# A change to a kernel

A Trainium2 kernel in raw Bass. Each change is traced through the code before it is run; then its result is given, and at the end why.

## The inputs

From the reference program:

~~~python
kernel_name = 'mk_gnn_resnorm_d2_gnn_r32_1cd0ec'
~~~

The reference program's inputs, by name, type and shape:

~~~text
x: float32 [3125, 128]
src: int32 [100000]
dst: int32 [100000]
edge_weight: float32 [100000]
L0_gnn_Ws: float32 [2, 128, 128]
L0_gnn_bs: float32 [2, 128]
L0_gnn_Wn: float32 [2, 128, 128]
L0_gnn_bn: float32 [2, 128]
L0_gnn_Wa: float32 [2, 256]
L0_gnn_ba: float32 [2]
L0_gnn_gamma: float32 [2, 128]
L0_gnn_beta: float32 [2, 128]
L1_gnn_kernel: float32 [128, 128]
L1_gnn_bias: float32 [128]
~~~

## The kernel

This version passes the check below. Parts that the changes do not touch are left out, as marked.

~~~python
from contextlib import ExitStack
import concourse.bass as bass
from concourse import mybir
ALU = mybir.AluOpType
ACT = mybir.ActivationFunctionType
AX = mybir.AxisListType
F32 = mybir.dt.float32
F16 = mybir.dt.float16
BF16 = mybir.dt.bfloat16
I32 = mybir.dt.int32
I16 = mybir.dt.int16
U8 = mybir.dt.uint8
EPS_NORM = 1e-5
EPS_SCORE = 1e-6
SCALE = float(1 << 15)
BOUND = (60000.0 + 4095.0 / 256) / SCALE
ROUND = float(3 << 22)
def gnn_kernel(nc, x, src, dst, edge_weight, Ws, bs, Wn, bn, Wa, ba, gamma, beta, kernel1, bias1, out):
    N, D = x.shape
    E = src.shape[0]
    L = Ws.shape[0]
    P = 125
    T = N // P
# ... lines 24 to 26 left out
    PER_BANK = 4
    BANKFULS = -(-T // PER_BANK)
    NW = D + 2
    ONE, B = D, D + 1
    WIN = 2
    GW = 25
    KEYS = WIN * T
    COLS = -(-N // (WIN * P))
    GROUPS = -(-N // (WIN * GW))
    SLOTS = 128
    HV = 128
# ... lines 38 to 41 left out
    SPLIT = [(0, 9), (9, 17), (17, 25)]
    CW = COLS * P * WIN
    GC = GW * WIN
    JT = 5
    JC = JT * P
    NJ = T // JT
    READY = [-(-(j + 1) * JC // GC) for j in range(NJ)]
    RING = 4
    def span(q):
        return range(q * PER_BANK, min(T, (q + 1) * PER_BANK))
    CHUNKS = L * NJ
    STEPS = [(c, r) for c in range(NJ) for r in range(T)]
    EARLY = 5 * PER_BANK
    STEPS += [(c, r) for rs in (range(EARLY), range(EARLY, T)) for c in (NJ, NJ + 1) for r in rs]
    STEPS += [(c, r) for c in range(NJ + 2, CHUNKS) for r in range(T)]
# ... lines 57 to 63 stand in the diff
        n = READY[j + 1] - READY[j]
        for k in range(n):
            COUNT_AT[READY[j] + k] = j * T + int((k + 0.5) * 22 / n)
    def pieces_of(q, l):
# ... lines 68 to 70 left out
    PIECES, NODE_AT, PIECE_BANK = [], [], []
# ... lines 72 to 79 left out
    for q, at in ((0, 46), (1, 71), (2, 96)):
        for k, kind in enumerate(pieces_of(q, 1)):
            place(at + 2 * k + (k > 0), (kind, q, 1), 7)
    for q, at in ((3, 119), (5, 146)):
        for k, kind in enumerate(pieces_of(q, 1)):
            for r in (q, q + 1):
                if kind in pieces_of(r, 1):
                    place(at + 2 * k + (k > 0) + r - q, (kind, r, 1), (7, 6, 5, 4)[(2 * k + r - q) % 4])
# ... lines 88 to 96 stand in the diff
    def by_scalar(piece):
        return piece[0] in ("turn", "logit", "last", "parts")
    PIECE_NO = {p: i for i, p in enumerate(PIECES)}
    def copied_count(piece):
        scalar = by_scalar(piece)
        return sum(by_scalar(p) == scalar for p in PIECES[:PIECE_NO[piece] + 1])
    V_PARTS = [(3, "den"), (4, "sums"), (9, "residual"), (10, "stats"), (11, "spread"), (17, "gamma"), (18, "beta")]
    V_OUTER = [(19, "again"), (20, "stats2"), (21, "spread2"), (24, "norm2")]
    S_PARTS = [(7, "gelu"), (15, "norm")]
    def parts_after(n, table, outer=()):
# ... lines 107 to 112 left out
    with ExitStack() as ctx:
        def sb(name, shape, dt=F32):
            return ctx.enter_context(nc.sbuf_tensor(name, shape, dt))
        def sem(name):
            return ctx.enter_context(nc.semaphore(name))
        ps = ctx.enter_context(nc.psum_tensor("ps", [128, 8, 512], F32))
        xs = sb("xs", [P, T, D])
        xa = sb("xa", [128, T * D])
        nb = sb("nb", [128, T * NW])
# ... lines 122 to 125 left out
        wpairs = sb("weight_pairs", [128, COLS * 5 * GW, 2, 2], F16)
        hot = sb("hot", [128, 2 * GW * (HV + KEYS)], F16)
# ... lines 128 to 151 left out
        hcur = sb("hcur", [P, 2, 2, D])
# ... lines 153 to 167 left out
        accT = xa[:, 0:N]
        accum = xa[0:P, 0:T * D].rearrange("p (t d) -> p t d", d=D)
        NB = [a[0:P, 0:T * NW].rearrange("p (t d) -> p t d", d=NW) for a in (nb, nb2)]
        KW = nb[:, 0:2 * KEYS * GW].bitcast(F16).rearrange("q (s w j k) -> q s w j k", s=2, w=GW, j=2)
# ... lines 172 to 178 stand in the diff
        flat = arena[:]
        class Carve:
            def __init__(self):
                self.at = 0
            def __call__(self, parts, n):
# ... lines 184 to 196 left out
        both_e = cut(P, K)
        parts_e = cut(P, K).bitcast(F16).rearrange("p (k j) -> p k j", j=2)
        above = cut(P, (COLS * P + 1) // 2).bitcast(F16)[:, 0:COLS * P]
        rise = cut(P, (T + 2) // 2).bitcast(F16)[:, 0:T + 1]
# ... lines 201 to 207 stand in the diff
        cut = Carve()
        src_i = cut(P, K).bitcast(I32)
        dst_i = cut(P, K).bitcast(I32)
# ... lines 211 to 286 left out
        A_hot = sem("C_onehots_ready")
        A_bank = sem("C_banks_ready")
        A_ev = sem("C_banks_copied")
# ... lines 290 to 296 stand in the diff
        spread2_ok = sem("outer_deviations_ready")
        aggr_ok = sem("means_and_variances_ready")
        root_ok = sem("inverse_roots_ready")
        norm_ok = sem("rows_normalised")
        new_x = sem("features_ready")
        v_chain = sem("vector_chain_of_chunks")
# ... lines 303 to 309 stand in the diff
        C_ev = sem("W_banks_copied")
        C_t = sem("W_transposes_ready")
        C_tev = sem("W_transposes_copied")
        C_h = sem("h_rows_copied")
        C_o = sem("out_products_ready")
        C_add = sem("out_products_added")
# ... lines 316 to 337 left out
        tiles = "(t p) d -> p t d"
        ROWS = ((0, 112), (112, P))
# ... lines 340 to 343 left out
        PART_HALVES = ((0, 8), (8, COLS))
# ... lines 345 to 365 left out
        LAST_G = GROUPS - 5 * LAST
        FREE_A, FREE_AEV = 4, 3
        FREE_B = RING
        FREE_C, FREE_CEV, FREE_T, FREE_TEV, FREE_O, FREE_ADD = 4, 3, 14, 2, 7, 7
        BUILD_BANK = (4, 5, 6)
# ... lines 371 to 378 stand in the diff
                column(i * 2 + 4, 0, 5, 3)
            for s in range(3 + 2 * ((LAST - 3) // 2), LAST):
                column(s, s % 2, 5, 3)
            column(LAST, LAST % 2, LAST_G, 3)
        def behind_items(ks):
# ... lines 384 to 398 left out
        def products_in(ng, g):
            at, found = -1, []
            for kind, a, b in column_items(ng):
                if kind == "build":
                    at = a
# ... lines 404 to 411 left out
        def general_loads(sp, l):
            if l == 0:
                sp.wait_ge(A_ev, 3 * READY[0] + FREE_AEV)
                sp.dma_start(src_i, src.rearrange("(p k) -> p k", k=K)).then_inc(g_in, 16)
# ... lines 416 to 422 stand in the diff
                sp.dma_start(a_table.rearrange("(o n) d -> o (n d)", o=1), ab[0:1, 0:N]).then_inc(tab, 16)
            else:
                wait_units(sp, units_by(L))
                sp.dma_start(h_table.rearrange(tiles, p=P), so[:]).then_inc(tab, 16)
            sp.wait_ge(tab, 32 * (l + 1) if l < L else 32 * L + 16)
        @block.sync
        def _(sp):
            by_k = "(p k) -> p k"
            for r0, r1 in ROWS:
                sp.dma_start(dst_e[r0:r1], dst.rearrange(by_k, k=K)[r0:r1]).then_inc(dst_in, 16)
            for r0, r1 in ((0, 112), (112, P - 1)):
                sp.dma_start(prev_e[1 + r0:1 + r1], dst[0:E - K].rearrange(by_k, k=K)[r0:r1]).then_inc(dst_in, 16)
            for r0, r1 in ROWS:
                sp.dma_start(src_e[r0:r1], src.rearrange(by_k, k=K)[r0:r1]).then_inc(src_in, 16)
            sp.wait_ge(src_in, 32)
            for r0, r1 in ROWS:
                sp.dma_start(xs[r0:r1], x.rearrange(tiles, p=P)[r0:r1]).then_inc(xs_in, 16)
            for r0, r1 in ROWS:
                sp.dma_start(wgt_e[r0:r1], edge_weight.rearrange(by_k, k=K)[r0:r1]).then_inc(wgt_in, 16)
# ... lines 442 to 446 left out
                sp.dma_start(gam[:, l, :], gamma[l].partition_broadcast(P)).then_inc(w_in[1], 16)
                sp.dma_start(bet[:, l, :], beta[l].partition_broadcast(P)).then_inc(w_in[1], 16)
            sp.dma_start(kern[:], kernel1).then_inc(w_in[1], 16)
# ... lines 450 to 462 stand in the diff
            for q in range(BANKFULS):
                t = span(q)
                sp.wait_ge(fin_ok, q + 1)
                for r0, r1 in ROWS:
                    sp.dma_start(out.rearrange(tiles, p=P)[r0:r1, t.start:t.stop, :], so[r0:r1, t.start:t.stop, :]).then_inc(out_ok, 16)
            sp.wait_ge(out_ok, 32 * BANKFULS)
# ... lines 469 to 476 left out
        def _(pool):
# ... lines 478 to 482 left out
            nc.gpsimd.iota(iota16[:], pattern=[[1, HV]], base=0, channel_multiplier=0, allow_small_or_imprecise_dtypes=True).then_inc(reps, 1)
            nc.gpsimd.memset(minus_mid[:], -(KEYS - 1) / 2).then_inc(half_ok, 1)
            nc.gpsimd.memset(minus_half[:], -0.5).then_inc(half_ok, 1)
            nc.gpsimd.memset(limit[:], KEYS * KEYS / 4).then_inc(half_ok, 1)
            pool.wait_ge(z_out, 32)
            pool.wait_ge(bidx_ok, 1)
            for c in range(COLS):
                pool.indirect_dma_start(near_z[:, c, :] if c < NEAR else far_z[:, c - NEAR, :], None, z_words,
                                        bass.IndirectOffsetOnAxis(bidx[:, c:c + 1], 0)).then_inc(near_in if c < NEAR else far_in, 16)
            pool.wait_ge(w_out, 32)
            for c in range(COLS):
                pool.indirect_dma_start(parts_w[:, c, :], None, w_words,
                                        bass.IndirectOffsetOnAxis(bidx[:, c:c + 1], 0)).then_inc(parts_in, 16)
            pool.wait_ge(half_ok, 3)
            fast = is_fast(pool)
            with pool.If(fast == 1):
                k = 0
                for n in range(NSTEPS + 1):
                    parts = parts_after(n, V_PARTS, V_OUTER) if n < NSTEPS else [("spread", CHUNKS - 1), ("spread2", CHUNKS - 1)]
# ... lines 502 to 505 left out
                for q in range(BANKFULS):
                    spread(pool, k + q, q % 2, len(span(q))).then_inc(y_ok, 1)
            with pool.If(fast == 0):
                uses = 0
                for l in range(PASSES):
                    pool.wait_ge(tab, 32 * (l + 1) if l < L else 32 * L + 16)
                    with pool.Fori(0, K) as k:
                        pool.wait_ge(g_idx[l], k * 2 + 2)
                        pool.wait_ge(g_msg[l], k + 1)
                        pool.sem_inc(g_go[l], 1)
                        if l < L:
                            pool.indirect_dma_start(rows, None, node_table, bass.IndirectOffsetOnAxis(gidx, 0)).then_inc(g_rows[l], 16)
                            pool.indirect_dma_start(a_dst, None, a_table, bass.IndirectOffsetOnAxis(aidx, 0)).then_inc(g_rows[l], 16)
                        else:
                            pool.indirect_dma_start(rows[:, 0:D], None, h_table, bass.IndirectOffsetOnAxis(gidx, 0)).then_inc(g_rows[l], 16)
# ... lines 521 to 523 left out
                for q in range(BANKFULS):
                    spread(pool, uses + q, q % 2, len(span(q))).then_inc(y_ok, 1)
        def wait_copied(eng, piece):
            eng.wait_ge(pc_sa if by_scalar(piece) else pc_sv, copied_count(piece))
        def count_group(pe, G):
            slot = G % 2
            pe.wait_ge(A_hot, G + 1)
            for i, (w0, w1) in enumerate(SPLIT):
                pe.wait_ge(A_ev, G * 3 + (i + 1))
                for w in range(w0, w1):
                    last = pe.matmul(ps[:, 4 + i, (w - w0) * KEYS:(w - w0 + 1) * KEYS], HI[:, slot, w, :],
                                     KEY[:, slot, w, :], start=True, stop=True)
                last.then_inc(A_bank, 1)
        def attention_step(pe, n):
            c, r = STEPS[n]
            nbl = NB[c // NJ]
# ... lines 540 to 552 stand in the diff
            for k in range(JT):
                last = pe.matmul(ps[0:P, SUM_BANK[c] + k // 3, (k % 3) * (D + 1):(k % 3 + 1) * (D + 1)],
                                 SC[n % RING][:, k * P:(k + 1) * P], nbl[:, r, 0:D + 1],
                                 start=(r == 0 and k % 3 == 0), stop=False, skip_group_check=True)
            last.then_inc(B_mm, 1)
        def unit(pe, i):
# ... lines 559 to 579 left out
            else:
                c0, c1 = l
# ... lines 582 to 588 left out
        def bank_free(pe, i):
            b = PIECE_BANK[i]
            before = [k for k in range(i) if PIECE_BANK[k] == b]
            if before:
                wait_copied(pe, PIECES[before[-1]])
            elif b in BUILD_BANK:
                pe.wait_ge(A_ev, 3 * GROUPS + FREE_AEV)
        def piece(pe, i):
# ... lines 597 to 599 left out
            if kind == "turn":
                pe.wait_ge(new_x, (l - 1) * NJ + t[-1] // JT + 1)
                for k in t:
                    last = pe.transpose(ps[:, b, (k - t[0]) * P:(k - t[0] + 1) * P], xs[:, k, :], ident[0:P, 0:P])
            elif l:
                wait_copied(pe, ("turn", q, l))
# ... lines 606 to 612 left out
            if kind == "parts":
                if q == 0:
                    pe.wait_ge(parts_in, 16 * COLS)
                c0, c1 = PART_HALVES[q % 2]
# ... lines 617 to 627 left out
            if kind == "self":
                for m, k in enumerate(t[2:]):
                    last = pe.matmul(ps[0:P, b, m * D:(m + 1) * D], xT[:, k * P:(k + 1) * P], wideS[:, l, :], start=True, stop=True)
            if kind == "last":
# ... lines 632 to 644 stand in the diff
                for i, at in enumerate(NODE_AT):
# ... lines 646 to 663 stand in the diff
                for r in span(q):
                    last = pe.transpose(ps[0:P, bank, (r % PER_BANK) * P:(r % PER_BANK + 1) * P],
                                        W[par][:, r, k * P:(k + 1) * P], ident[0:P, 0:P])
                last.then_inc(C_t, 1)
            def product(sp, par, q, ks, turned):
                pe.wait_ge(C_tev, turned)
                if q == 0:
                    pe.wait_ge(C_h, sp + 1)
                pe.wait_ge(C_add, sp * 7 + (FREE_ADD + (q - 2 if q >= 3 else (0, -2, -1)[q])))
                n = len(span(q)) * P
                for k in range(ks):
                    last = pe.matmul(ps[:, OUT_BANK[q % 3], 0:n], hcur[:, par, k, :],
                                     WT[k][:, q * PER_BANK:q * PER_BANK + len(span(q)), :].rearrange("p r c -> p (r c)"),
                                     start=(k == 0), stop=(k == ks - 1))
                last.then_inc(C_o, 1)
# ... lines 679 to 697 stand in the diff
                pe.wait_ge(C_add, LAST * 7 + q + 1 + FREE_ADD)
                if q == 0:
                    pe.wait_ge(C_ev, LAST * 15 + 3 * LAST_G + FREE_CEV)
                elif q >= 3:
# ... lines 702 to 714 left out
        def general_products(pe, l):
# ... lines 716 to 724 left out
            pe.sem_inc(g_used[l], 1)
# ... lines 726 to 729 left out
        def _(pe):
# ... lines 731 to 764 left out
            pe.sem_inc(A_bank, FREE_A)
# ... lines 766 to 789 left out
        def turned(q):
            t = span(q)
            return xT[:, t.start * P:t.stop * P]
        def bank_of_turned(q):
            return ps[:, q % 4, 0:len(span(q)) * P]
        def count_copies(act, G):
# ... lines 796 to 803 stand in the diff
            if l and r % PER_BANK == 0:
                wait_copied(act, ("mixed", r // PER_BANK, 1))
            if l and r == 0:
                wait_copied(act, ("logit", ((j + 1) * JT - 1) // PER_BANK, 1))
            act.wait_ge(B_mm, n + 1)
            nc.scalar.activation(SC[n % RING], ab[:, j * JC:(j + 1) * JC], ACT.Sigmoid, bias=NB[l][:, r, B:B + 1]).then_inc(B_s, 1)
        def scalar_part(act, kind, c):
            l, j = c // NJ, c % NJ
            if kind == "gelu":
                act.wait_ge(pre_gelu, c + 1)
                u = accum[:, j * JT:(j + 1) * JT, :]
                nc.scalar.activation(u, u, ACT.Gelu).then_inc(gelu_ok, 1)
                return
            act.wait_ge(spread_ok, c + 1)
            for k in range(JT):
                t = j * JT + k
                last = nc.scalar.activation(xs[:, t, :], xs[:, t, :], ACT.Identity, bias=nmr[:, c % 2, k:k + 1], scale=rstd[:, c % 2, k:k + 1])
            last.then_inc(norm_ok, 1)
        def copy_unit(act, i):
# ... lines 823 to 827 left out
            if kind == "last":
                t = span(q)
                nc.scalar.copy(so[:, t.start:t.stop, :], ps[0:P, b, 0:len(t) * D].rearrange("p (t d) -> p t d", d=D)).then_inc(un_sa, 1)
            elif kind == "logit":
                n = len(span(q)) * P
                nc.scalar.activation(ab[:, q * PER_BANK * P:q * PER_BANK * P + n], ps[0:P, b, 0:n], ACT.Identity, bias=ba_b[:, l:l + 1]).then_inc(un_sa, 1)
# ... lines 834 to 840 left out
        def copy_piece(act, i):
# ... lines 842 to 844 left out
            if kind == "parts":
                copy_edges(b, 0, 2 + q // 2, *PART_HALVES[q % 2]).then_inc(pc_sa, 1)
            elif kind == "turn":
                nc.scalar.copy(xT[:, t[0] * P:t[0] * P + n], ps[:, b, 0:n]).then_inc(pc_sa, 1)
            elif kind == "logit":
                nc.scalar.activation(ab[:, t[0] * P:t[0] * P + n], ps[0:P, b, 0:n], ACT.Identity, bias=ba_b[:, l:l + 1]).then_inc(pc_sa, 1)
            else:
# ... lines 852 to 859 stand in the diff
                for kind, c in parts_after(n, S_PARTS):
                    scalar_part(act, kind, c)
                for i, at in enumerate(NODE_AT):
# ... lines 863 to 919 stand in the diff
        def output_rows(act):
            for q in range(BANKFULS):
                act.wait_ge(y_ok, q + 1)
                for k, t in enumerate(span(q)):
                    last = nc.scalar.activation(so[:, t, :], so[:, t, :], ACT.Identity, bias=nmr[:, q % 2, k:k + 1], scale=rstd[:, q % 2, k:k + 1])
                last.then_inc(fin_ok, 1)
        @block.scalar
        def _(act):
            act.dma_start(wideN[:, 0, 0:D], Wn[0]).then_inc(w_in[0], 16)
            act.dma_start(wa2[:, 0, :], Wa[0, D:2 * D].partition_broadcast(D)).then_inc(w_in[0], 16)
            act.dma_start(wa1[:, 0:1], Wa[0, 0:D].unsqueeze(1)).then_inc(w_in[0], 16)
            for r0, r1 in ROWS:
                act.dma_start(biasN[r0:r1, 0, 0:D], bn[0].partition_broadcast(r1 - r0)).then_inc(w_in[0], 16)
            act.dma_start(ba_b[:, 0:1], ba[0:1].partition_broadcast(P)).then_inc(w_in[0], 16)
            act.dma_start(wideS[:, 0, :], Ws[0]).then_inc(w_in[0], 16)
            for r0, r1 in ROWS:
                act.dma_start(biasS[r0:r1, 0, :], bs[0].partition_broadcast(r1 - r0)).then_inc(w_in[0], 16)
            by_rows = "(p b) w -> p (b w)"
            act.wait_ge(z_ok, 1)
            for r0, r1 in ROWS:
                act.dma_start(z_table.rearrange(by_rows, b=T)[r0:r1], both_e[r0:r1]).then_inc(z_out, 16)
            act.dma_start(wideN[:, 1, 0:D], Wn[1]).then_inc(wide1_in, 16)
            act.dma_start(wa2[:, 1, :], Wa[1, D:2 * D].partition_broadcast(D)).then_inc(wide1_in, 16)
            act.dma_start(wa1[:, 1:2], Wa[1, 0:D].unsqueeze(1)).then_inc(wide1_in, 16)
            for r0, r1 in ROWS:
                act.dma_start(biasN[r0:r1, 1, 0:D], bn[1].partition_broadcast(r1 - r0)).then_inc(wide1_in, 16)
            def features_copied(l):
                for q in range(1, BANKFULS, 2):
                    act.wait_ge(xt_ps, l * BANKFULS + q + 1)
                    nc.scalar.copy(turned(q), bank_of_turned(q)).then_inc(xt_sa, 1)
            features_copied(0)
            act.wait_ge(bound_ok, 1)
            nc.scalar.activation(parts_e[:, :, 0], bounded, ACT.Copy, scale=SCALE).then_inc(parts_ok, 1)
            act.wait_ge(rest_ok, 1)
            nc.scalar.copy(parts_e[:, :, 1], rest).then_inc(parts_ok, 1)
            act.wait_ge(parts_ok, 2)
            for r0, r1 in ROWS:
                act.dma_start(w_table.rearrange(by_rows, b=T)[r0:r1], parts_e.rearrange("p k j -> p (k j)").bitcast(F32)[r0:r1]).then_inc(w_out, 16)
# ... lines 958 to 996 left out
            with act.If(fast == 0):
                for l in range(PASSES):
# ... lines 999 to 1002 left out
                    if l < L:
# ... lines 1004 to 1006 left out
                        for j in range(NJ):
                            act.wait_ge(g_pre, l * NJ + j + 1)
# ... lines 1009 to 1011 left out
        def onehot_of(to, a, G, n):
            at = pairs[:, a, 2 * GW * G:2 * GW * (G + 1)] if isinstance(G, int) else pairs[:, a, bass.ds(G * (2 * GW), 2 * GW)]
            return nc.vector.tensor_tensor(to.rearrange("q w (v u) -> q w v u", u=2),
                                           at.rearrange("q (w u) -> q w u", u=2).unsqueeze(2).to_broadcast([128, GW, n // 2, 2]),
                                           iota16[:, 0:n].rearrange("q (v u) -> q v u", u=2).unsqueeze(1).to_broadcast([128, GW, n // 2, 2]),
                                           ALU.is_equal)
        def count_onehots(dve, G):
            dve.wait_ge(A_bank, G * 3 + 1)
            onehot_of(HI[:, G % 2], 0, G, HV)
            onehot_of(KEY[:, G % 2], 1, G, KEYS).then_inc(A_hot, 1)
        def product(dve, n):
            c, r = STEPS[n]
            j = c % NJ
# ... lines 1025 to 1031 stand in the diff
            marks[0] += 1
        def marked(dve):
            dve.wait_ge(v_chain, marks[0])
        def sums_of(c):
            parts = []
# ... lines 1037 to 1040 left out
        def vector_part(dve, kind, c):
            l, j = c // NJ, c % NJ
            t0 = j * JT
            y, u = xs[:, t0:t0 + JT, :], accum[:, t0:t0 + JT, :]
            if kind == "den":
                dve.wait_ge(B_mm, END[c] + FREE_B)
# ... lines 1047 to 1050 left out
            elif kind == "sums":
                marked(dve)
                if l == 0:
                    dve.wait_ge(pc_sv, copied_count(("self", (t0 + JT - 1) // PER_BANK, 0)))
                else:
                    dve.wait_ge(pc_sv, copied_count(("mixed" if j == NJ - 1 else "self", min((t0 + JT - 1) // PER_BANK, BANKFULS - 1), 1)))
                for sums, scores, t, n in sums_of(c):
                    for k in range(n):
# ... lines 1059 to 1065 stand in the diff
                mark(nc.vector.tensor_tensor(y, y, u, ALU.add))
            elif kind in ("stats", "stats2"):
                marked(dve)
                for k in range(JT):
# ... lines 1070 to 1076 left out
            elif kind == "norm2":
                dve.wait_ge(spread2_ok, c - NJ + 1)
                for k in range(JT):
                    last = nc.vector.tensor_scalar(y[:, k, :], y[:, k, :], mv[:, c % 2, k, 0:1], rstd[:, c % 2, k:k + 1], ALU.subtract, ALU.mult)
                last.then_inc(new_x, 1)
# ... lines 1082 to 1084 left out
            elif kind == "beta":
                marked(dve)
                last = nc.vector.tensor_tensor(y, y, bet[:, l, :].unsqueeze(1).to_broadcast([P, JT, D]), ALU.add)
                if l == 0:
                    last.then_inc(new_x, 1)
                else:
# ... lines 1091 to 1098 stand in the diff
            mark(last)
            marked(dve)
            nc.vector.tensor_scalar(veps[:, b, 0:n], mv[:, b, 0:n, 1], EPS_NORM, None, ALU.add)
            nc.vector.tensor_scalar(nmean[:, b, 0:n], mv[:, b, 0:n, 0], -1.0, None, ALU.mult).then_inc(aggr_ok, 1)
        def copy_products(dve, i):
# ... lines 1104 to 1116 left out
            elif kind == "mixed":
                wide(0, t[-1], 1)
                last = own(NW, t[0], min(2, len(t)))
# ... lines 1120 to 1131 stand in the diff
                    if at + 2 == n and not by_scalar(PIECES[i]):
                        copy_products(dve, i)
        def output_of(dve, q, sums, mark, marked):
            t, n = span(q), len(span(q))
# ... lines 1136 to 1142 left out
            if q >= 2:
                dve.wait_ge(fin_ok, q - 1)
            aggregate(dve, q % 2, n, mark, marked)
        def last_onehots(dve):
# ... lines 1147 to 1160 stand in the diff
                dve.wait_ge(C_o, sp * 7 + (q + 1 + FREE_O))
                dve.wait_ge(C_add, sp * 7 + (q + 1))
                nc.vector.tensor_tensor(part, part, ps[:, OUT_BANK[q % 3], 0:n], ALU.add).then_inc(C_add, 1)
            def column(s, par, ng, behind):
                for g in range(ng):
                    build(s * 5 + g, (par + g) % 2)
                    if g and behind > 1:
                        for q in products_in(ng, g - 1):
                            add(s - 1, q)
                    if g == 0 and behind > 2:
                        for q in products_in(5, 4):
                            add(s - 2, q)
# ... lines 1173 to 1202 left out
        def general_sums(dve, l):
# ... lines 1204 to 1233 left out
            with dve.Fori(0, K) as k:
                nc.vector.tensor_copy(gidx, g_i[:, bass.ds(k, 1)]).then_inc(g_idx[l], 1)
                nc.vector.tensor_copy(aidx, dst_i[:, bass.ds(k, 1)]).then_inc(g_idx[l], 1)
                dve.wait_ge(g_used[l], k + 1)
                nc.vector.tensor_scalar(oh_row, iota_f[0:P, 0:P], row[:, bass.ds(k, 1)], None, ALU.is_equal).then_inc(g_hot[l], 1)
                nc.vector.tensor_scalar(oh_blk, iota_f[0:P, 0:T], blk[:, bass.ds(k, 1)], None, ALU.is_equal).then_inc(g_hot[l], 1)
                dve.wait_ge(g_hot[l], k * 2 + 2)
                nc.vector.tensor_tensor(onehot, oh_row.unsqueeze(1).to_broadcast([P, T, P]), oh_blk.unsqueeze(2).to_broadcast([P, T, P]),
                                        ALU.mult).then_inc(g_oh[l], 1)
                if l < L:
                    dve.wait_ge(g_score[l], k + 1)
                    nc.vector.tensor_scalar(oh_s, oh_blk, score, None, ALU.mult)
                    nc.vector.tensor_scalar(msg, rows[:, 0:D], score, None, ALU.mult).then_inc(g_msg[l], 1)
                else:
                    dve.wait_ge(g_rows[l], k * 16 + 16)
                    nc.vector.tensor_scalar(msg, rows[:, 0:D], wgt[:, bass.ds(k, 1)], None, ALU.mult).then_inc(g_msg[l], 1)
            dve.wait_ge(g_used[l], K + 1)
            if l == L:
                for q in range(BANKFULS):
                    n = len(span(q))
                    sums = ps[0:P, q, 0:n * D].rearrange("p (t d) -> p t d", d=D)
# ... lines 1255 to 1262 left out
            for j in range(NJ):
                y, u = xs[:, j * JT:(j + 1) * JT, :], accum[:, j * JT:(j + 1) * JT, :]
                link(nc.vector.tensor_tensor(u, u, den[:, j * JT:(j + 1) * JT].unsqueeze(2).to_broadcast([P, JT, D]), ALU.mult))
                nc.vector.tensor_tensor(u, u, so[:, j * JT:(j + 1) * JT, :], ALU.add).then_inc(g_pre, 1)
                dve.wait_ge(g_gelu, l * NJ + j + 1)
                dve.wait_ge(xs_in, 32)
                link(nc.vector.tensor_tensor(y, y, u, ALU.add))
                link(normalise(j))
# ... lines 1271 to 1277 stand in the diff
        g_steps = [0]
        g_spreads = [0]
        @block.vector
        def _(dve):
# ... lines 1282 to 1299 left out
            nc.vector.scalar_tensor_tensor(both_e, dst_e, float(N), src_e, ALU.mult, ALU.add).then_inc(z_ok, 1)
# ... lines 1301 to 1306 left out
            dve.sem_inc(consts, 1)
# ... lines 1308 to 1313 left out
            nc.vector.tensor_scalar(bidx[:], bidx_f[:], float(LASTB), float(BLOCK), ALU.min, ALU.mult).then_inc(bidx_ok, 1)
# ... lines 1315 to 1326 left out
            def copy_units(units):
                for kind, q, l in units:
# ... lines 1329 to 1332 left out
                    if kind == "wide":
                        t0, n, m, to, bias = 3 * q, min(3, T - 3 * q), NW, NB[0], biasN
                    else:
                        t0, n, m, to, bias = q * PER_BANK, len(span(q)), D, so, biasS
# ... lines 1337 to 1400 left out
~~~

## The check

Each version is built for the chip and then run in the instruction-level simulator with its race detector on. The run must end, and the outputs must be finite and agree with the reference within bounds. A version can fail by a data race, a semaphore race, a deadlock, NaN or inf, wrong values, a read of memory that it has not written, or a refusal by the build. The simulator fills memory that was never written with NaN and refuses most reads of bytes that still belong to an earlier tile. The race detector takes semaphore waits and drains, with what follows from them, as order. Queue order serves between TensorE's matmuls and transposes, except in the row-tile case below; on another engine it does not order a compute instruction's write after an earlier compute instruction's read, whatever the distance. It also counts as data races, when nothing orders them, two engines on one PSUM bank and 32-partition quadrant, reads included; two matmuls from different row tiles of one tiling mode into one bank and quadrant; and two Pool instructions in which different Q7 cores both read or both write the same 16 partitions, the cores being counted from each operand's start partition. A wait on an engine's compute instruction covers its earlier compute instructions. Most reads of SBUF or PSUM bytes last written under another tensor's name are refused, padding included.

## Change 1, to the kernel above

~~~diff
--- before.py
+++ after.py
@@ -57,7 +57,7 @@
     NSTEPS = len(STEPS)
     FIRST_STEP = [min(n for n, s in enumerate(STEPS) if s[0] == c) for c in range(CHUNKS)]
     END = [max(n for n, s in enumerate(STEPS) if s[0] == c) + 1 for c in range(CHUNKS)]
-    SUM_BANK = [0, 2, 0, 2, 0, 2, 0, 4, 0, 2]
+    SUM_BANK = [0, 2, 0, 2, 0, 2, 0, 2, 0, 2]
     STEP_OF = {s: n for n, s in enumerate(STEPS)}
     COUNT_AT = {}
     for j in range(NJ - 1):
@@ -88,9 +88,13 @@
     for q, at in ((0, 196), (1, 202), (2, 226)):
         place(at, ("turn", q, 2), 7)
         place(at + 3, ("last", q, 2), 7)
-    ENDING = [("sums", CHUNKS - 1), ("build", 0), ("turn", 3, 2), ("residual", CHUNKS - 1), ("build", 1), ("last", 3, 2),
-              ("outer", CHUNKS - 1), ("build", 2), ("again", CHUNKS - 1), ("turn", 4, 2), ("last", 4, 2), ("build", 3), ("turn", 5, 2), ("last", 5, 2),
-              ("build", 4), ("turn", 6, 2), ("last", 6, 2)]
+    KEY_STEP = (128, 150, 186, 204, 224)
+    BUILD_STEP = (177, 179, 193, 211, 231)
+    ENDING = [("sums", CHUNKS - 1), ("column", 0), ("column", 1), ("gelu", CHUNKS - 1), ("product", 0), ("build", 5), ("column", 2), ("product", 1),
+              ("residual", CHUNKS - 1), ("turn", 3, 2), ("last", 3, 2), ("column", 3), ("product", 2), ("norm", CHUNKS - 1), ("build", 6),
+              ("column", 4), ("product", 3), ("outer", CHUNKS - 1), ("turn", 4, 2), ("last", 4, 2), ("column", 5), ("product", 4), ("build", 7),
+              ("again", CHUNKS - 1), ("column", 6), ("turn", 5, 2), ("last", 5, 2), ("product", 5), ("build", 8), ("turn", 6, 2), ("last", 6, 2),
+              ("product", 6), ("build", 9)]
     for item in ENDING:
         if item[0] in ("turn", "last"):
             place(NSTEPS, item, 7)
@@ -172,7 +176,6 @@
         HI = hot[:, 0:2 * GW * HV].rearrange("q (s w v) -> q s w v", s=2, v=HV)
         KEY = hot[:, 2 * GW * HV:].rearrange("q (s w v) -> q s w v", s=2, v=KEYS)
         x_in = hot[:].bitcast(F32)[0:P, 0:T * D].rearrange("p (t d) -> p t d", d=D)
-        x_tail = nb[0:P, 2 * KEYS * GW:2 * KEYS * GW + JC // P * D].rearrange("p (t d) -> p t d", d=D)
         ident16 = score_bufs[:, 0:64].bitcast(BF16)
         identh = nb2[:, 2 * COLS * SLOTS - NEAR * SLOTS:2 * COLS * SLOTS - NEAR * SLOTS + 64].bitcast(F16)
         SC = [score_bufs[:, j * JC:(j + 1) * JC] for j in range(RING)]
@@ -201,7 +204,17 @@
         halves = cut(P, 2 * T).rearrange("p (a b) -> p a b", a=2)
         near_q = cut(P, NEAR * SLOTS).rearrange("p (c e) -> p c e", c=NEAR)
         below = cut(P, COLS * T).rearrange("p (c b) -> p c b", b=T)
-        C = flat[0:P, 0:-(-T * CW // 4)].bitcast(U8)[:, 0:T * CW].rearrange("p (r c) -> p r c", r=T)
+        C_WORDS = -(-T * JC // 4)
+        C_WIDE = [JC] * (NJ - 1) + [GROUPS * GC - (NJ - 1) * JC]
+        counts = [flat[0:P, j * C_WORDS:j * C_WORDS + -(-T * w // 4)].bitcast(U8)[:, 0:T * w].rearrange("p (r c) -> p r c", r=T)
+                  for j, w in enumerate(C_WIDE)]
+        spare = (NJ - 1) * C_WORDS + -(-T * C_WIDE[-1] // 4)
+        assert spare + JT * D <= 20352
+        slot1 = GW * HV // 2
+        x_of = [hot[:].bitcast(F32)[0:P, slot1:slot1 + JT * D], hot[:].bitcast(F32)[0:P, slot1 + JT * D:slot1 + 2 * JT * D],
+                flat[0:P, spare:spare + JT * D], hot[:].bitcast(F32)[0:P, slot1:slot1 + JT * D],
+                nb[0:P, 2 * KEYS * GW:2 * KEYS * GW + JT * D]]
+        x_of = [v.rearrange("p (t d) -> p t d", d=D) for v in x_of]
         cut = Carve()
         W = [cut(P, T * 2 * P).rearrange("p (r c) -> p r c", r=T) for _ in range(2)]
         WT = [cut(P, T * P).rearrange("p (r q) -> p r q", r=T) for _ in range(2)]
@@ -290,7 +303,6 @@
         B_s = sem("scores_ready")
         B_p = sem("counted_scores_ready")
         B_mm = sem("attention_steps_done")
-        B_ev = sem("sums_copied")
         pre_gelu = sem("pre_gelu_ready")
         gelu_ok = sem("gelu_ready")
         spread_ok = sem("deviations_ready")
@@ -303,7 +315,7 @@
         pc_ps = sem("pieces_ready")
         pc_sv = sem("pieces_copied_by_vector")
         pc_sa = sem("pieces_copied_by_scalar")
-        x0_in = sem("input_reloaded")
+        x0_in = [sem(f"input_reloaded{j}") for j in range(NJ)]
         C_hot = sem("W_onehots_ready")
         C_key = sem("W_keys_ready")
         C_bank = sem("W_banks_ready")
@@ -371,8 +383,8 @@
         TURN_BANK = (0, 1)
         OUT_BANK = (7, 2, 3)
         BACK_BANK = (4, 5, 6)
+        FIRST_BANK = (2, 3)
         def columns_loop(eng, column):
-            column(1, 1, 5, 1)
             column(2, 0, 5, 2)
             with eng.Fori(0, (LAST - 3) // 2) as i:
                 column(i * 2 + 3, 1, 5, 3)
@@ -416,7 +428,7 @@
                 sp.dma_start(dst_i, dst.rearrange("(p k) -> p k", k=K)).then_inc(g_in, 16)
                 sp.dma_start(wgt, edge_weight.rearrange("(p k) -> p k", k=K)).then_inc(g_in, 16)
                 sp.dma_start(bias_rows, bias1.partition_broadcast(P)).then_inc(g_in, 16)
-                sp.dma_start(x_in, x.rearrange(tiles, p=P)).then_inc(x0_in, 16)
+                sp.dma_start(x_in, x.rearrange(tiles, p=P)).then_inc(x0_in[0], 16)
             if l < L:
                 wait_units(sp, units_by(l))
                 sp.dma_start(node_table.rearrange(tiles, p=P), NB[0]).then_inc(tab, 16)
@@ -450,13 +462,17 @@
             sp.dma_start(bi1[:], bias1.unsqueeze(1)).then_inc(w_in[1], 16)
             fast = is_fast(sp)
             with sp.If(fast == 1):
-                sp.wait_ge(A_bank, 3 * GROUPS + FREE_A)
-                early = T - JT
-                for r0, r1 in ROWS:
-                    sp.dma_start(x_in[r0:r1, 0:early, :], x.rearrange(tiles, p=P)[r0:r1, 0:early, :]).then_inc(x0_in, 16)
+                def reload(j):
+                    for r0, r1 in ROWS:
+                        sp.dma_start(x_of[j][r0:r1], x.rearrange(tiles, p=P)[r0:r1, j * JT:(j + 1) * JT, :]).then_inc(x0_in[j], 16)
+                reload(2)
                 sp.wait_ge(B_mm, END[NJ - 1] + FREE_B)
-                for r0, r1 in ROWS:
-                    sp.dma_start(x_tail[r0:r1], x.rearrange(tiles, p=P)[r0:r1, early:T, :]).then_inc(x0_in, 16)
+                reload(4)
+                sp.wait_ge(C_bank, 3 * 2 + FREE_C)
+                reload(0)
+                reload(1)
+                sp.wait_ge(new_x, NJ + 1)
+                reload(3)
             with sp.If(fast == 0):
                 for l in range(PASSES):
                     general_loads(sp, l)
@@ -540,13 +556,7 @@
             if n == FIRST_STEP[c]:
                 before = [b for b in range(c) if SUM_BANK[b] == SUM_BANK[c]]
                 if before:
-                    pe.wait_ge(B_ev, before[-1] + 1)
-                if SUM_BANK[c] == 4:
-                    for i, p in enumerate(PIECES):
-                        if PIECE_BANK[i] in (4, 5):
-                            last_of = p
-                    pe.wait_ge(pc_sv, copied_count(("mixed", BANKFULS - 1, 1)))
-                    pe.wait_ge(pc_sa, copied_count(("logit", BANKFULS - 1, 1)))
+                    pe.wait_ge(pre_gelu, before[-1] + 1)
             if c >= NJ and r % PER_BANK == 0:
                 wait_copied(pe, ("mixed", r // PER_BANK, 1))
             pe.wait_ge(B_p, n + 1)
@@ -632,13 +642,33 @@
                 for m, k in enumerate(t):
                     last = pe.matmul(ps[0:P, b, m * D:(m + 1) * D], xT[:, k * P:(k + 1) * P], kern[:], start=True, stop=True)
             last.then_inc(pc_ps, 1)
+        def early_slot(G):
+            return 1 if G == 1 else 0
+        def build(pe, G, slot, i):
+            w0, w1 = SPLIT[i]
+            pe.wait_ge(C_hot, G + 1)
+            pe.wait_ge(C_ev, G * 3 + (i + 1))
+            for w in range(w0, w1):
+                for j in range(2):
+                    last = pe.matmul(ps[:, BUILD_BANK[i], (w - w0) * KEYS:(w - w0 + 1) * KEYS], HI[:, slot, w, :],
+                                     KW[:, slot, w, j, :], start=(j == 0), stop=(j == 1))
+            last.then_inc(C_bank, 1)
         def attention_products(pe):
             pe.wait_ge(w_in[L - 1], LOADS[L - 1])
             pe.wait_ge(wide_ok, L)
             wait_units(pe, len(UNITS) - 1)
             pe.sem_inc(B_mm, FREE_B)
+            pe.sem_inc(C_bank, FREE_C)
             for n in range(NSTEPS):
                 attention_step(pe, n)
+                for G, at in enumerate(BUILD_STEP):
+                    if at == n:
+                        if G == 0:
+                            pe.wait_ge(A_ev, 3 * GROUPS + FREE_AEV)
+                            pe.wait_ge(pc_sv, copied_count(("mixed", BANKFULS - 1, 1)))
+                            pe.wait_ge(pc_sa, copied_count(("logit", BANKFULS - 1, 1)))
+                        for i in range(3):
+                            build(pe, G, early_slot(G), i)
                 for G, at in COUNT_AT.items():
                     if at == n:
                         count_group(pe, G)
@@ -646,18 +676,8 @@
                     if at == n:
                         piece(pe, i)
         def last_products(pe):
-            pe.sem_inc(C_bank, FREE_C)
             pe.sem_inc(C_t, FREE_T)
             pe.sem_inc(C_o, FREE_O)
-            def build(G, slot, i):
-                w0, w1 = SPLIT[i]
-                pe.wait_ge(C_hot, G + 1)
-                pe.wait_ge(C_ev, G * 3 + (i + 1))
-                for w in range(w0, w1):
-                    for j in range(2):
-                        last = pe.matmul(ps[:, BUILD_BANK[i], (w - w0) * KEYS:(w - w0 + 1) * KEYS], HI[:, slot, w, :],
-                                         KW[:, slot, w, j, :], start=(j == 0), stop=(j == 1))
-                last.then_inc(C_bank, 1)
             def turn(par, q, k, evacs, n, bank):
                 pe.wait_ge(C_ev, evacs)
                 pe.wait_ge(C_tev, n + 1)
@@ -679,19 +699,37 @@
             def column(s, par, ng, behind):
                 for kind, a, b in column_items(ng):
                     if kind == "build":
-                        build(s * 5 + a, (par + a) % 2, b)
+                        build(pe, s * 5 + a, (par + a) % 2, b)
                     elif kind == "turn":
                         turn(1 - par, a, b, s * 15 + FREE_CEV, (s - 1) * 14 + (2 * a + b), TURN_BANK[b])
                     else:
                         product(s - 1, 1 - par, a, 2, (s - 1) * 14 + (2 * a + 2 + FREE_TEV))
-            pe.wait_ge(B_ev, CHUNKS - 2)
+            def first_column_product(q):
+                pe.wait_ge(C_tev, 2 * q + 2 + FREE_TEV)
+                if q == 0:
+                    pe.wait_ge(C_h, 1)
+                    pe.wait_ge(pre_gelu, CHUNKS)
+                elif q >= 2:
+                    pe.wait_ge(C_add, FREE_ADD + q - 1)
+                n = len(span(q)) * P
+                for k in range(2):
+                    last = pe.matmul(ps[:, FIRST_BANK[q % 2], 0:n], hcur[:, 0, k, :],
+                                     WT[k][:, q * PER_BANK:q * PER_BANK + len(span(q)), :].rearrange("p r c -> p (r c)"),
+                                     start=(k == 0), stop=(k == 1))
+                last.then_inc(C_o, 1)
+            pe.wait_ge(pre_gelu, CHUNKS - 1)
             for item in ENDING:
                 if item[0] == "build":
                     for i in range(3):
-                        build(item[1], item[1] % 2, i)
+                        build(pe, item[1], item[1] % 2, i)
+                elif item[0] == "column":
+                    for k in range(2):
+                        turn(0, item[1], k, 15 + FREE_CEV, 2 * item[1] + k, TURN_BANK[k])
+                elif item[0] == "product":
+                    first_column_product(item[1])
                 elif item[0] in ("turn", "last"):
                     piece(pe, PIECE_NO[item])
-            pe.wait_ge(B_ev, CHUNKS)
+            pe.wait_ge(pre_gelu, CHUNKS)
             pe.wait_ge(pc_sa, copied_count(("last", BANKFULS - 1, 2)))
             columns_loop(pe, column)
             def back(q):
@@ -796,8 +834,21 @@
             for i, (w0, w1) in enumerate(SPLIT):
                 act.wait_ge(A_bank, G * 3 + (i + 1 + FREE_A))
                 n = (w1 - w0) * WIN
-                nc.scalar.copy(C[:, :, G * GC + WIN * w0:G * GC + WIN * w0 + n],
-                               ps[0:P, 4 + i, 0:n * T].rearrange("p (c r) -> p r c", r=T)).then_inc(A_ev, 1)
+                sums = ps[0:P, 4 + i, 0:n * T].rearrange("p (c r) -> p r c", r=T)
+                c0 = G * GC + WIN * w0
+                j = min(c0 // JC, NJ - 1)
+                here = n if j == NJ - 1 else min(n, (j + 1) * JC - c0)
+                last = nc.scalar.copy(counts[j][:, :, c0 - j * JC:c0 - j * JC + here], sums[:, :, 0:here])
+                if here < n:
+                    last = nc.scalar.copy(counts[j + 1][:, :, 0:n - here], sums[:, :, here:n])
+                last.then_inc(A_ev, 1)
+        def build_copy(act, G, g, par, i):
+            w0, w1 = SPLIT[i]
+            act.wait_ge(C_bank, G * 3 + (i + 1 + FREE_C))
+            n = (w1 - w0) * WIN
+            c0 = g * GC + WIN * w0
+            nc.scalar.activation(W[par][:, :, c0:c0 + n], ps[0:P, BUILD_BANK[i], 0:n * T].rearrange("p (c r) -> p r c", r=T), ACT.Copy,
+                                 scale=1.0 / SCALE).then_inc(C_ev, 1)
         def attention_score(act, n):
             c, r = STEPS[n]
             l, j = c // NJ, c % NJ
@@ -852,8 +903,14 @@
                 nc.scalar.copy(so[:, t[0]:t[-1] + 1, :], ps[0:P, b, 0:len(t) * D].rearrange("p (t d) -> p t d", d=D)).then_inc(pc_sa, 1)
         def attention_scores(act):
             wait_units(act, len(UNITS) - 1)
+            act.sem_inc(C_ev, FREE_CEV)
             for n in range(NSTEPS):
                 attention_score(act, n)
+                for G, at in enumerate(BUILD_STEP):
+                    if at + 3 == n:
+                        act.wait_ge(B_p, max(END[NJ], END[NJ + 1]))
+                        for i in range(3):
+                            build_copy(act, G, G, 0, i)
                 for G, at in COUNT_AT.items():
                     if at + 3 == n:
                         count_copies(act, G)
@@ -863,57 +920,49 @@
                     if at + 3 == n and by_scalar(PIECES[i]):
                         copy_piece(act, i)
         def last_copies(act):
-            act.sem_inc(C_ev, FREE_CEV)
             act.sem_inc(C_tev, FREE_TEV)
-            def build(G, g, par, i):
-                w0, w1 = SPLIT[i]
-                act.wait_ge(C_bank, G * 3 + (i + 1 + FREE_C))
-                n = (w1 - w0) * WIN
-                c0 = g * GC + WIN * w0
-                nc.scalar.activation(W[par][:, :, c0:c0 + n], ps[0:P, BUILD_BANK[i], 0:n * T].rearrange("p (c r) -> p r c", r=T), ACT.Copy,
-                                     scale=1.0 / SCALE).then_inc(C_ev, 1)
             def turn(sp, q, k, n, bank):
                 act.wait_ge(C_t, n + (1 + FREE_T))
                 act.wait_ge(C_o, sp * 7 + (q + 1))
                 m = len(span(q))
                 nc.scalar.copy(WT[k][:, q * PER_BANK:q * PER_BANK + m, :],
                                ps[0:P, bank, 0:m * P].rearrange("p (r c) -> p r c", c=P)).then_inc(C_tev, 1)
-            def rows_of_h(s, par, ks, behind):
-                if behind > 1:
+            def rows_of_h(s, par, ks):
+                if not isinstance(s, int) or s > 1:
                     act.wait_ge(C_o, s * 7)
-                else:
-                    act.wait_ge(pc_sa, copied_count(("last", BANKFULS - 1 if behind else 0, 2)))
                 h = so[:, bass.ds(s * 2, ks), :] if not isinstance(s, int) else so[:, 2 * s:2 * s + ks, :]
                 nc.scalar.copy(hcur[:, par, 0:ks, :], h).then_inc(C_h, 1)
             def first_product(q):
                 n = len(span(q)) * P
                 act.wait_ge(C_o, q + 1 + FREE_O)
-                nc.scalar.activation(accT[:, q * PER_BANK * P:q * PER_BANK * P + n], ps[:, OUT_BANK[q % 3], 0:n], ACT.Identity,
+                nc.scalar.activation(accT[:, q * PER_BANK * P:q * PER_BANK * P + n], ps[:, FIRST_BANK[q % 2], 0:n], ACT.Identity,
                                      bias=bi1[:]).then_inc(C_add, 1)
             def column(s, par, ng, behind):
-                rows_of_h(s, par, 2 if ng == 5 else 1, behind)
+                rows_of_h(s, par, 2 if ng == 5 else 1)
                 act.wait_ge(C_t, s * 14)
                 for kind, a, b in column_items(ng):
                     if kind == "build":
-                        build(s * 5 + a, a, par, b)
+                        build_copy(act, s * 5 + a, a, par, b)
                     elif kind == "turn":
                         turn(s - 1, a, b, (s - 1) * 14 + (2 * a + b), TURN_BANK[b])
-                    elif behind == 1 and a:
-                        first_product(a - 1)
-                if behind == 1:
-                    first_product(BANKFULS - 1)
             act.wait_ge(B_p, NSTEPS)
-            rows_of_h(0, 0, 2, 0)
+            act.wait_ge(pc_sa, copied_count(("last", 0, 2)))
+            rows_of_h(0, 0, 2)
+            rows_of_h(1, 1, 2)
             for item in ENDING:
                 if item[0] == "build":
                     for i in range(3):
-                        build(item[1], item[1], 0, i)
+                        build_copy(act, item[1], item[1] - 5, 1, i)
+                elif item[0] == "column":
+                    for k in range(2):
+                        turn(0, item[1], k, 2 * item[1] + k, TURN_BANK[k])
+                elif item[0] == "product":
+                    first_product(item[1])
                 elif item[0] in ("turn", "last"):
                     copy_piece(act, PIECE_NO[item])
-                elif item[0] == "sums":
-                    scalar_part(act, "gelu", item[1])
-                elif item[0] == "residual":
-                    scalar_part(act, "norm", item[1])
+                elif item[0] in ("gelu", "norm"):
+                    scalar_part(act, item[0], item[1])
+            act.wait_ge(pc_sa, copied_count(("last", BANKFULS - 1, 2)))
             columns_loop(act, column)
             for q in range(BANKFULS):
                 turn(LAST, q, 0, LAST * 14 + q, TURN_BANK[q % 2])
@@ -1025,7 +1074,7 @@
             if c < NJ and r == 0:
                 dve.wait_ge(A_ev, 3 * READY[j] + FREE_AEV)
             dve.wait_ge(B_s, n + 1)
-            nc.vector.tensor_tensor(SC[n % RING], SC[n % RING], C[:, r, j * JC:(j + 1) * JC], ALU.mult).then_inc(B_p, 1)
+            nc.vector.tensor_tensor(SC[n % RING], SC[n % RING], counts[j][:, r, 0:JC], ALU.mult).then_inc(B_p, 1)
         marks = [0]
         def mark(ins):
             ins.then_inc(v_chain, 1)
@@ -1059,7 +1108,6 @@
                         last = nc.vector.scalar_tensor_tensor(accum[:, t + k, :], sums[:, k, :], den[:, t + k:t + k + 1], so[:, t + k, :],
                                                               ALU.mult, ALU.add)
                 last.then_inc(pre_gelu, 1)
-                dve.sem_inc(B_ev, 1)
             elif kind == "residual":
                 dve.wait_ge(gelu_ok, c + 1)
                 dve.wait_ge(xs_in, 32)
@@ -1091,8 +1139,8 @@
                     mark(last)
             elif kind == "again":
                 marked(dve)
-                dve.wait_ge(x0_in, 64)
-                mark(nc.vector.tensor_tensor(y, y, x_tail if j == NJ - 1 else x_in[:, t0:t0 + JT, :], ALU.add))
+                dve.wait_ge(x0_in[j], 32)
+                mark(nc.vector.tensor_tensor(y, y, x_of[j], ALU.add))
         def aggregate(dve, b, n, mark, marked):
             for k in range(n):
                 last = nc.vector.bn_aggr(mv[:, b, k, :], stats[:, k, :])
@@ -1120,12 +1168,36 @@
             else:
                 last = own(0, t[2], len(t) - 2)
             last.then_inc(pc_sv, 1)
+        def build_keys(dve, G, slot):
+            onehot_of(KEY[:, slot], 1, G, KEYS).then_inc(C_key, 1)
+        def weighted_keys(dve, G, slot):
+            dve.wait_ge(C_key, G + 1)
+            at = wpairs[:, G * GW:(G + 1) * GW] if isinstance(G, int) else wpairs[:, bass.ds(G * GW, GW)]
+            nc.vector.tensor_tensor(KW[:, slot].rearrange("q w j (v u) -> q w j v u", u=2),
+                                    KEY[:, slot].rearrange("q w (v u) -> q w v u", u=2).unsqueeze(2).to_broadcast([128, GW, 2, KEYS // 2, 2]),
+                                    at.unsqueeze(3).to_broadcast([128, GW, 2, KEYS // 2, 2]),
+                                    ALU.mult).then_inc(C_hot, 1)
+        def early_build(dve, n):
+            for G, at in enumerate(KEY_STEP):
+                if at == n:
+                    if G == 0:
+                        dve.wait_ge(A_bank, 3 * GROUPS + FREE_A)
+                        dve.wait_ge(B_mm, END[NJ - 1] + FREE_B)
+                        dve.wait_ge(pc_sa, copied_count(("parts", 3, 0)))
+                    elif G >= 2:
+                        dve.wait_ge(C_bank, (1 if G == 2 else G) * 3 + FREE_C)
+                    build_keys(dve, G, early_slot(G))
+                if at + 2 == n:
+                    onehot_of(HI[:, early_slot(G)], 0, G, HV)
+                if at + 4 == n:
+                    weighted_keys(dve, G, early_slot(G))
         def attention_weights(dve):
             for n in range(NSTEPS):
                 for G, at in COUNT_AT.items():
                     if max(at - 1, 0) == n:
                         count_onehots(dve, G)
                 product(dve, n)
+                early_build(dve, n)
                 for kind, c in parts_after(n, V_PARTS, V_OUTER):
                     vector_part(dve, kind, c)
                 for i, at in enumerate(NODE_AT):
@@ -1147,14 +1219,9 @@
             dve.sem_inc(C_add, FREE_ADD)
             def build(G, slot):
                 dve.wait_ge(C_bank, G * 3 + 1)
-                onehot_of(KEY[:, slot], 1, G, KEYS).then_inc(C_key, 1)
+                build_keys(dve, G, slot)
                 onehot_of(HI[:, slot], 0, G, HV)
-                dve.wait_ge(C_key, G + 1)
-                at = wpairs[:, G * GW:(G + 1) * GW] if isinstance(G, int) else wpairs[:, bass.ds(G * GW, GW)]
-                nc.vector.tensor_tensor(KW[:, slot].rearrange("q w j (v u) -> q w j v u", u=2),
-                                        KEY[:, slot].rearrange("q w (v u) -> q w v u", u=2).unsqueeze(2).to_broadcast([128, GW, 2, KEYS // 2, 2]),
-                                        at.unsqueeze(3).to_broadcast([128, GW, 2, KEYS // 2, 2]),
-                                        ALU.mult).then_inc(C_hot, 1)
+                weighted_keys(dve, G, slot)
             def add(sp, q):
                 n = len(span(q)) * P
                 part = accT[:, q * PER_BANK * P:q * PER_BANK * P + n]
@@ -1271,7 +1338,7 @@
                 link(nc.vector.tensor_tensor(y, y, gam[:, l, :].unsqueeze(1).to_broadcast([P, JT, D]), ALU.mult))
                 link(nc.vector.tensor_tensor(y, y, bet[:, l, :].unsqueeze(1).to_broadcast([P, JT, D]), ALU.add))
                 if l == L - 1:
-                    dve.wait_ge(x0_in, 16)
+                    dve.wait_ge(x0_in[0], 16)
                     link(nc.vector.tensor_tensor(y, y, x_in[:, j * JT:(j + 1) * JT, :], ALU.add))
                     link(normalise(j))
                 dve.sem_inc(g_x, 1)
~~~

### Trace

**1. Hunks in order.**
- `SUM_BANK[7]`: 4 becomes 2.
- `KEY_STEP`, `BUILD_STEP`, `ENDING`: groups 0 to 4 are built inside the attention steps; groups 5 to 9 and column 0 move to the ending.
- `x_tail` goes. `C` becomes `counts[j]`; `x_of` is placed in `hot`, `flat` and `nb`.
- `B_ev` becomes `pre_gelu`, and `x0_in` becomes a list.
- `columns_loop` starts at 2. `FIRST_BANK` is (2, 3).
- SP reloads each chunk separately.
- PE, ACT and DVE get `build`, `build_copy` and `early_build`. The increments of `C_bank` and `C_ev` move earlier.

**2. Numbers.** T=25, N=3125, KEYS=50, GROUPS=63, COLS=13, JC=625, D=128, READY=[13,25,38,50,63]. The steps run 0–124 for chunks 0–4; chunk 5 takes 125–144 and 165–169; chunk 6 takes 145–164 and 170–174. Chunks 7, 8 and 9 start at 175, 200 and 225. END[5]=170, END[6]=175, NSTEPS=250.

**3. Arena.** C_WORDS=3907. The last count block has 25·650 bytes, or 4063 words, so `spare`=19691. Adding 640 gives 20331, within the asserted 20352. W[0] is words 0–6250, W[1] ends at 12500, and the WT pair ends at 18750. `x_of[2]` lies above all of them.

**4. Does a split count copy lose columns?** G=12, i=1: c0=618, n=16, here=7; the other 9 go to `counts[1][0:9]`. G=24, i=2: c0=1234, end 1250, no split. G=62 ends at 3150, which is column 650 of block 4. Only the second copy increments `A_ev`, and it covers the first. READY[0]=13 gives 650 columns, at least 625. Nothing is lost.

**5. W[0] over counts.** W[0] overlaps `counts[0]` and `counts[1]`, last read at steps 169 and 174. The first write is at ACT step 180 behind `act.wait_ge(B_p, max(END[NJ], END[NJ + 1]))`, which is 175. W[1] and WT are written only after `act.wait_ge(B_p, NSTEPS)`. Both overlaps are ordered.

**6. Early one-hot slots.** G=0 to 4 use slots 0,1,0,0,0. Before the first, DVE waits for all `A_bank`, and for `B_mm` of END[4], which frees NB[0] under KW. G=2 waits `C_bank` 7 (G0 done), G=3 waits 13 (G2 done), G=4 waits 16 (G3 done). G=1 follows the G0 waits on the same engine. KW fills nb words 0–2500; `x_of[4]` starts at 2500.

**7. Can the early builds lock?** PE at step 179 needs `C_ev` 4 to 6, from ACT step 180. ACT step 180 needs `B_mm` 181, which after FREE_B=4 is 177 steps, already done by PE. `B_p` 175 is also met. G=2 at 193 needs 9, supplied at ACT 182. DVE at 204 needs G2 from PE 193, and at 224 needs G3 from PE 211. There is no cycle. The placement of `("parts", 3, 0)` is left out; its wait at 128 would stick only if that piece came later than about step 129. The printed slots from step 46 through the round at 146 are for layer 1, and `identh` lies in nb2, which layer 1 overwrites, so the parts precede that.

**8. PSUM banks 4 to 6.** Could a layer 1 piece still be read there at step 177? The last printed placements in these banks start at 146 and step by two, so they end long before. Beyond the explicit waits, the step's own `pe.wait_ge(B_p, n + 1)` covers earlier DVE copies, and through `B_s` the earlier ACT ones. The later pieces name bank 7.

**9. Sum banks.** Chunk 7 in banks 2/3 waits `pre_gelu` 6, chunk 5's sums. These are issued about DVE step 174 and need only steps below 170. `pre_gelu` rides on the last reading instruction. Chunk 9 waits 8. Chunk 8 in banks 0/1 is read before `pre_gelu` 9, which PE awaits before the first turn. `first_column_product(0)` waits 10 before writing banks 2/3.

**10. Reloads into hot.** In fp32 words HI slot 1 is 1600–3200. `x_of[0]` and `x_of[3]` are 1600–2240, `x_of[1]` is 2240–2880. Reloads 0 and 1 wait `C_bank` 10, so G0 and G1 are done. Reload 3 waits `new_x` 6, which is chunk 5's `norm2`, later than its `again`. Group 5 rewrites HI slot 1 after `again` of chunk 8 (about step 245); the following `stats2` runs `marked`, so that read is complete. The waits of 32 match two DMAs each.

**11. Reload 2 without a wait.** Words 19691–20331 are written after `is_fast(sp)` only. Could the edge phase still be reading there? The carve sizes are in left-out lines. The printed cuts (`above` 813 words, `below` 325, a few of K) are small beside 19691, so no overlap is shown.

**12. Ending, PE against ACT.** Turn n=0,1 need `C_tev` 1,2, granted. Column 1 needs 3,4 from ACT's column 0. Product 0 needs 4. Column 2 needs 5,6, from ACT's column 1. Product 2 needs `C_tev` 8 and `C_add` 8; ACT's product 0 supplies the latter. Last trip: product 6 needs `C_tev` 16 and `C_add` 12, both earlier in ACT's list. Build 5 needs `C_ev` 16 to 18, and 18 is reached by G4's copies. DVE build 5 waits `C_bank` 16, G3 done; build 6 waits 19, G4 done; build 9 waits 28, G7 done. ACT `gelu` needs DVE `sums`, first in DVE's order; `norm` precedes `outer`. The DVE walk over `ENDING` is left out, so its treatment of the new kinds cannot be read.

**13. accT over accum.** Product 0 writes words 0–499, whose residual reads precede `B_p` 250. Product 4 reaches 2499, chunk 8 ground, with its residual near step 234. Product 5 touches chunk 9's words 2560 and up, after `norm`, which waits for `spread_ok` 10, downstream of `residual`. Ordered.

**14. Hand-over to column 2.** Product q=1 of column 1 uses bank 2, last used by first product 6. Its own wait is `C_add` 12, too low by itself. However q=0 comes first on PE and waits 14, all seven first products. ACT's wait `C_o` 14 frees hcur slot 0, and `C_t` 28 frees W[0]. `C_ev` 33 equals thirty copies plus 3. `C_h` reaches 2 before column 1's product, from rows 2 and 3 after `("last", 0, 2)`.

**15. Weighing.** No printed line yields a fault. The residual risks are the unwaited reload 2 and the unseen DVE ending loop. The riskiest new access is the W[0] copy over live counts, closed by the `B_p` wait of 175. The forecast is a pass.

Verdict before the run: it passes the check (chance of passing: 77 in 100).

### Result

The version passed the check. It also gave the right result on a Trainium2 chip.

## Why change 1 passed

A near version failed with a data race:

~~~text
RaceCondition: Single-core race (core 0)
WRITE(hot) without proper synchronization with prior op READ(hot) which is DVE instruction #581, but this WRITE is only synchronized with DVE instructions through #579. The current op is SDMA packets on HWDGE queue of SP (qSPDynamicHW) engines 0,1,2,3,4,5,6,7,8,9,10,11,12,13,14,15 (#27 on engine 0).
Prior Instruction I-10632 : DVE TensorTensor wait:S[input_reloaded0]>=32 out=[dt.float32@xs_set:[[3200, 125], [1, 640]]] in=[dt.float32@xs_set:[[3200, 125], [1, 640]], dt.float32@hot_set+1600:[[4450, 125], [1, 640]]] op=AluOpType.add  update:S[vector_chain_of_chunks]++1
[cut]
~~~

From that version to this one (the hunks that bear on the fault; 6 others are left out):

~~~diff
--- before.py
+++ after.py
@@ -318,5 +317,4 @@
         pc_sa = sem("pieces_copied_by_scalar")
         x0_in = [sem(f"input_reloaded{j}") for j in range(NJ)]
-        again_ok = sem("first_outer_residual_done")
         C_hot = sem("W_onehots_ready")
         C_key = sem("W_keys_ready")
@@ -474,5 +472,5 @@
                 reload(0)
                 reload(1)
-                sp.wait_ge(again_ok, 1)
+                sp.wait_ge(new_x, NJ + 1)
                 reload(3)
             with sp.If(fast == 0):
@@ -1145,6 +1142,4 @@
                 dve.wait_ge(x0_in[j], 32)
                 mark(nc.vector.tensor_tensor(y, y, x_of[j], ALU.add))
-                if j == 0:
-                    dve.sem_inc(again_ok, 1)
         def aggregate(dve, b, n, mark, marked):
             for k in range(n):
~~~

The tightest reuse is `x_of[0]` and `x_of[3]`, both at word 1600 of `hot`. `reload(3)` overwrites bytes that the `again` add of chunk 5 reads. The passing version orders this with `sp.wait_ge(new_x, NJ + 1)`. `new_x` reaches 5 in layer 0, and the sixth increment rides on the last `norm2` instruction of chunk 5 through `last.then_inc(new_x, 1)`. That instruction is issued after `again`, and a `marked` wait in `stats2` stands between them. By the check's stated rule, a wait on it covers the earlier DVE read.

The near version waited for `again_ok`, raised by a separate `dve.sem_inc(again_ok, 1)` after the add. Its message names I-10632, the add that waits for `input_reloaded0` and reads `hot_set+1600`. It is DVE #581, while the SP-queue write is ordered only through #579. The message does not name the reload, but the layout does. Of the SP loads into `hot` under `fast == 1`, only `reload(0)` and `reload(3)` write words 1600 to 2240. The add waits for `reload(0)`, so the unordered write is `reload(3)`, the one behind the changed wait.

The deciding rule comes from the Trainium skill's PSUM page: an increment carried by a sequencer instruction can fire while earlier engine work is in flight, whereas one attached to the engine instruction fires on completion. The message agrees.

The trace in hindsight. Step 10 decided the near version's risk: it tied `reload(3)` to `norm2` of chunk 5, "later than its `again`". It took the order from `norm2`'s place after `again` and did not spell out that the increment sits on the engine instruction itself. 

Step 11 rested on carve sizes in left-out lines, step 7 on the unseen placement of `("parts", 3, 0)`, and step 12 on the unseen DVE walk over `ENDING`. Step 8 also leaned on unseen placement code. The pass settles these doubts for the simulator, with no race or hang found; the chip run shows a right result and no more.

To carry over. When a buffer is reloaded by DMA after an engine has read it, check that the awaited increment rides on that read or on a later compute instruction of the same engine, or comes after a wait or drain that covers the read, and not on a separate `sem_inc` behind it with no such wait or drain between.
